# A change to a kernel

A Trainium2 kernel in raw Bass. Each change is traced through the code before it is run; then its result is given, and at the end why.

## The kernel

This version passes the check below. Parts that the changes do not touch are left out, as marked.

~~~python
from contextlib import ExitStack
import concourse.bass as bass
from concourse import mybir
ALU = mybir.AluOpType
ACT = mybir.ActivationFunctionType
AX = mybir.AxisListType
F32 = mybir.dt.float32
BF16 = mybir.dt.bfloat16
EPS = 1e-5
P = 128
def build(nc, x, ln_gamma, ln_beta, in_proj_w, conv_w, conv_b, x_proj_w, dt_proj_w, dt_proj_b, A_log, D,
          out_proj_w, centroids, ln_g, ln_b, w1, b1, w2, b2, out):
    B, L, DM = x.shape
    DI, NS = A_log.shape
    R = dt_proj_w.shape[1]
    K = conv_w.shape[1]
    E, F, _ = w1.shape
    TB = L // P
    NC = DI // P
    NF = F // P
    BC = 2 * NS
    PADL = K - 1
    EXPERTS = 8
    SCATTERS = 6
    LAG = 2
    AHEAD = 3
    GROUPS = (tuple(range(B - 1)), (B - 1,))
    NG = len(GROUPS)
    NT = [len(g) * TB + E - 1 for g in GROUPS]
    ROUNDS = [len(g) * TB for g in GROUPS]
    FIRST = [sum(NT[:g]) for g in range(NG + 1)]
# ... lines 32 to 38 left out
    with ctx:
        def sb(name, shape, dt=F32):
            return ctx.enter_context(nc.sbuf_tensor(name, shape, dt))
        def ps(name, shape, dt=F32):
            return ctx.enter_context(nc.psum_tensor(name, shape, dt))
        def sem(name):
            return ctx.enter_context(nc.semaphore(name))
# ... lines 46 to 55 left out
        ident = sb("ident", [P, P])
# ... lines 57 to 59 left out
        Aneg = sb("Aneg", [P, NC, NS])
        winT = sb("winT", [P, NC, K, P])
        wzT = sb("wzT", [P, DI])
        xpT = sb("xpT", [P, NC, 3 * BC + R])
        dtwT = sb("dtwT", [P, NC, P])
        woT = sb("woT", [P, NC, DM])
        w1T = w1_raw[:, :, :].rearrange("p (e j) d -> p e (j d)", e=E)
        w2T = w2_raw[:, :, :].rearrange("p e (j d) -> p e j d", j=NF)
        lnb_diag = sb("lnb_diag", [P, E, E])
        b1_split = sb("b1_split", [E, 3, F], BF16)
        b1_rows = sb("b1_rows", [3, E, F], BF16)
        ones16 = sb("ones16", [P, P], BF16)
        before32 = sb("before32", [P, P])
        before = sb("before", [P, P], BF16)
# ... lines 74 to 87 left out
        xres = [sb(f"xres{i}", [P, TB, DM]) for i in range(2)]
        hT = sb("hT", [P, PADL + L])
        room = sb("room", [P, 5, NC, L])
        u, uD, av, ww, lw = (room[:, i] for i in range(5))
# ... lines 92 to 148 left out
        hh = sb("hh", [P, NF, P])
        b1_sb = hh[0:E, :, :].rearrange("p j s -> p (j s)")
        b1_rest = hn[0:E, :]
        yg = xe
        res = base
# ... lines 154 to 156 left out
        psF = [ps(f"psF{i}", [P, 512]) for i in range(2)]
        psU = ps("psU", [P, 512])
        psD = ps("psD", [P, 512])
        x_tiles = [nc.dram_tensor(f"x_tiles{g}", [NT[g] * P, DM], F32).ap() for g in range(NG)]
        y_tiles = [nc.dram_tensor(f"y_tiles{g}", [NT[g] * P, DM], F32).ap() for g in range(NG)]
        b1_turn = nc.dram_tensor("b1_turn", [E, 3, F], BF16).ap()
        CHUNKS = [[(lo, min(lo + 4, NT[g])) for lo in range(0, NT[g], 4)] for g in range(NG)]
        S = {}
        for name in """vec_in win_in convw_in xp_in dtw_in wo_in alog_in b2_in w1_in w2_in
                ident_ok pick_ok pads_ok firstw_ok vecT_mm vec_ok tap_ok win_mm win_ok small_mm small_ok
                aexp_ok aneg_ok w1_mm w1_ok w2_mm w2_ok diag_ok b1_mm b1_split_ok b1_turn_in b1_rows_in w1g_ok b1_in
                ones_ok before_ok consts_ok zero_ok tiles_zero rank_ok
                hot16_ok rank_mm slot_ok te_ok xsT_mm xsT_ok up_mm relu_ok hh_mm hh_ok down_mm ys_ok gate_ok
                stat_ok xh_ok xres_ok hT_mm hT_ok conv_mm u_ok uD_ok z_mm zs_ok xp_mm rest_ok parts_ok
                dtlow_ok dt_mm av_ok rv_ok zz_ok ww_ok lw_ok nc_ok tv_ok dt_ok dtu_ok
                Bb_mm dBu_ok Cb_mm Cb_ok dA_ok h_ok hC_ok sum_mm
                yz_ok yzT_mm yzT_ok op_mm x1_ok nr_ok xe_ok base_ok xeT_mm xeT_ok aff_mm mx_ok gex_ok hot_ok
                hotT_mm hotT_ok b2_mm b2_ok res_ok
                vv_ok y_ok vv2_ok y2_ok lny_ok dve_chain""".split():
            S[name] = sem(name)
        x_in = [sem(f"x_in{b}") for b in range(B)]
        stored = [sem(f"stored{b}") for b in range(B)]
        scattered = [sem(f"scattered{g}") for g in range(NG)]
        y_stored = [sem(f"y_stored{g}") for g in range(NG)]
        gathered = [sem(f"gathered{b}") for b in range(B)]
        xs_in = [[sem(f"xs_in{g}_{i}") for i in range(len(CHUNKS[g]))] for g in range(NG)]
        def col(name, i=0):
            return vec[:, rows[name] + i:rows[name] + i + 1]
        FRONT = (("front_moments", 0), ("front_root", 1), ("front_norm", 2), ("front_turn", 3), ("front_conv0", 4),
                 ("front_conv1", 5), ("front_z", 6), ("front_silu", 6), ("front_xproj", 7), ("front_uD", 8),
                 ("front_low", 8), ("front_parts", 9), ("front_dt", 9), ("front_abs", 9), ("front_exp", 10),
                 ("front_rounding", 11), ("front_sub", 11), ("front_log", 11), ("front_add", 12),
                 ("front_dtu", 14), ("front_res", 15))
        TAIL = (("tail_turn", 0), ("tail_proj", 1), ("tail_moments", 2), ("tail_root", 3), ("tail_norm", 4),
                ("tail_xeT", 5), ("tail_base", 6), ("tail_aff", 6), ("tail_choose", 6), ("tail_gate", 7),
                ("tail_rank", 7), ("tail_hot", 7), ("tail_bias", 8))
        TAIL_SOON = (("tail_turn", 0), ("tail_proj", 1), ("tail_moments", 1), ("tail_root", 2), ("tail_norm", 2),
                     ("tail_xeT", 3), ("tail_base", 3), ("tail_aff", 4), ("tail_choose", 4), ("tail_gate", 5),
                     ("tail_rank", 5), ("tail_hot", 6), ("tail_bias", 7))
        LAST = 140
        agenda = [[] for _ in range(LAST + 1)]
        for b in range(1, B):
            for name, at in FRONT:
                agenda[NS * (b - 1) + at].append((name, b))
        routed = []
        for b in range(B):
            begin = NS * (b + 1) + (10 if b < B - 2 else 3 if b < B - 1 else 1)
            for name, at in TAIL if b < B - 2 else TAIL_SOON:
                agenda[begin + at].append((name, b))
                if name == "tail_rank":
                    for g in range(NG):
                        if b == GROUPS[g][-1]:
                            agenda[begin + at].append(("route", g))
                            blocks = [(b2, j) for b2 in GROUPS[g] for j in range(TB)]
                            for i, block_ in enumerate(blocks):
                                agenda[begin + at + i // SCATTERS].append(("scatter", block_))
                            routed.append(begin + at + (len(blocks) - 1) // SCATTERS)
                            agenda[routed[g]].append(("load_tiles", g))
        for e in range(E):
            agenda[EXPERTS + e].append(("turn_expert", e))
            agenda[EXPERTS + E + e // 3].append(("b1_shift", e))
            agenda[EXPERTS + E + 4 + e].append(("gamma_w1", e))
        agenda[EXPERTS + E + 3].append(("split_b1", 0))
        at = 0
        done = []
        for g in range(NG):
            begin, at = at, max(at, routed[g] + 2)
            for m in range(FIRST[g], FIRST[g + 1] + 1):
                if g and at == begin and m == FIRST[g]:
                    continue
                last = m == FIRST[g + 1]
                up = m if not last or g + 1 < NG and routed[g + 1] + 2 <= at else None
                agenda[at].insert(0 if at > NS * B else len(agenda[at]),
                                  ("tile", (up, m - 1 if m > FIRST[g] else None, at > NS * B)))
                at += 1
            done.append(at)
# ... lines 233 to 238 left out
        def first_late(d):
            return d == min(s[1][1] for a in agenda for s in a if s[0] == "tile" and s[1][2] and s[1][1] is not None)
        def steps(n, have):
            for name, i in agenda[n]:
                if name in have:
                    have[name](i)
        block = ctx.enter_context(nc.Block())
        @block.sync
        def _(sp_):
            def load_x(b):
                if b >= 2:
                    sp_.wait_ge(S["xh_ok"], b - 1)
                    sp_.wait_ge(S["xres_ok"], b - 1)
                sp_.dma_start(xt[b % 2][:, :, :], x[b].rearrange("(j p) d -> p j d", p=P)).then_inc(x_in[b], 16)
# ... lines 253 to 258 left out
            for name, v in (("ln_g", ln_g), ("ln_b", ln_b), ("cent", centroids)):
                sp_.dma_start(vec_rows[rows[name]:rows[name] + E, :], v).then_inc(S["vec_in"], 16)
            sp_.dma_start(b1_sb[:, :], b1).then_inc(S["b1_in"], 16)
            load_x(1)
            for e in range(E):
# ... lines 264 to 271 left out
            load_x(2)
            sp_.wait_ge(S["b1_split_ok"], 3)
            sp_.dma_start(b1_turn, b1_split[:, :, :]).then_inc(S["b1_turn_in"], 16)
            sp_.wait_ge(S["b1_turn_in"], 16)
            sp_.dma_start(b1_rows[:, :, :], b1_turn.rearrange("e i f -> i e f")).then_inc(S["b1_rows_in"], 16)
            load_x(3)
            def load_tiles(g):
                sp_.wait_ge(scattered[g], 16 * TB * len(GROUPS[g]))
                if g:
                    sp_.wait_ge(S["hC_ok"], B * NS)
                for (lo, hi), xs_ok in zip(CHUNKS[g], xs_in[g]):
                    sp_.dma_start(xs[g][:, lo:hi, :], x_tiles[g][lo * P:hi * P, :].rearrange("(i p) d -> p i d", p=P))\
                       .then_inc(xs_ok, 16)
            def store_tiles(g):
                for lo, hi in CHUNKS[g]:
                    sp_.wait_ge(S["ys_ok"], FIRST[g] + hi)
                    sp_.dma_start(y_tiles[g][lo * P:hi * P, :].rearrange("(i p) d -> p i d", p=P), ys[g][:, lo:hi, :])\
                       .then_inc(y_stored[g], 16)
# ... lines 290 to 293 left out
        def _(pe):
            def turn_weights_0():
                pe.wait_ge(S["ident_ok"], 2)
                pe.wait_ge(S["vec_in"], 16 * 8)
                pe.transpose(psF[0][:, 0:n_rows], vec_rows[:, :], ident[0:n_rows, 0:n_rows])\
                  .then_inc(S["vecT_mm"], 1)
                for c in range(NC):
                    pe.wait_ge(S["tap_ok"], K * (c + 1))
                    bank = (psU, psD)[c]
                    for k in range(K):
                        t = pe.transpose(bank[:, k * P:(k + 1) * P], win_tap[:, c, k, :], ident[:, :])
                    t.then_inc(S["win_mm"], 1)
                for c in range(NC):
                    t = pe.transpose(psF[1][:, c * P:(c + 1) * P], win_raw[:, NC + c, :], ident[:, :])
                t.then_inc(S["win_mm"], 1)
                pe.wait_ge(S["xp_in"], 16)
                pe.wait_ge(S["dtw_in"], 16)
                pe.wait_ge(S["wo_in"], 16)
                pe.wait_ge(S["vec_ok"], 1)
                pe.wait_ge(S["win_ok"], 1)
                for c in range(NC):
                    pe.transpose(psF[0][:, c * 64:c * 64 + R + BC], xp_raw[:, c * P:(c + 1) * P],
                                 ident[0:R + BC, 0:R + BC])
                    pe.transpose(psU[0:R, c * P:(c + 1) * P], dtw_raw[:, c, :], ident[:, :])
                for c in range(NC):
                    t = pe.transpose(psF[0][:, 128 + c * P:128 + (c + 1) * P], wo_raw[:, c * P:(c + 1) * P],
                                     ident[:, :])
                t.then_inc(S["small_mm"], 1)
            def turn_expert(e):
                pe.wait_ge(S["w1_in"], 16 * E)
                pe.wait_ge(S["w2_in"], 16 * E)
                if e == 0:
                    pe.wait_ge(S["u_ok"], 2 * 2)
                else:
                    pe.wait_ge(S["w1_ok"], e)
                for j in range(NF):
                    t = pe.transpose(psU[:, j * P:(j + 1) * P], w1_raw[:, e * NF + j, :], ident[:, :])
                t.then_inc(S["w1_mm"], 1)
                if e:
                    pe.wait_ge(S["w2_ok"], e)
                for j in range(NF):
                    t = pe.transpose(psD[:, j * P:(j + 1) * P], w2_raw[:, e, j * P:(j + 1) * P], ident[:, :])
                t.then_inc(S["w2_mm"], 1)
            def b1_shift(e):
                if e == 0:
                    pe.wait_ge(S["w1_ok"], E)
                    pe.wait_ge(S["diag_ok"], 1)
                    pe.wait_ge(S["b1_in"], 16)
                pe.matmul(psU[0:E, :], lnb_diag[:, e, :], w1T[:, e, :], start=(e == 0), stop=False)
                if e == E - 1:
                    pe.matmul(psU[0:E, :], ident[0:E, 0:E], b1_sb[:, :], start=False, stop=True)\
                      .then_inc(S["b1_mm"], 1)
            def front_turn(b):
                if b == 0:
                    pe.wait_ge(S["small_ok"], 4)
                elif b != 2:
                    pe.wait_ge(S["u_ok"], 2 * b)
                else:
                    pe.wait_ge(S["b1_split_ok"], 3)
                pe.wait_ge(S["xh_ok"], b + 1)
                for j in range(TB):
                    t = pe.transpose(psU[:, j * P:(j + 1) * P], xh[:, j, :], ident[:, :])
                t.then_inc(S["hT_mm"], 1)
            def front_conv(b, c):
                pe.wait_ge(S["hT_ok"], b + 1)
                if c == 0:
                    if b == 0:
                        pe.wait_ge(S["win_ok"], 2)
                        pe.wait_ge(S["pads_ok"], 1)
                    elif b != 2:
                        pe.wait_ge(S["u_ok"], 2 * b)
                    else:
                        pe.wait_ge(S["w2_ok"], E)
                bank = (psD, psU)[c]
                for k in range(K):
                    t = pe.matmul(bank[:, :], winT[:, c, k, :], hT[:, k:k + L], start=(k == 0), stop=(k == K - 1))
                t.then_inc(S["conv_mm"], 1)
            def front_z(b):
                for i in range(2):
                    if b == 0:
                        pe.wait_ge(S["small_ok"], 4)
                    else:
                        pe.wait_ge(S["rv_ok"], 2 * b)
                    if b >= 3:
                        pe.wait_ge(S["b2_ok"], b - 2)
                    for j in range(2):
                        t = pe.matmul(psF[i][:, j * DI:(j + 1) * DI],
                                      hT[:, PADL + (2 * i + j) * P:PADL + (2 * i + j + 1) * P], wzT[:, :],
                                      start=True, stop=True)
                    t.then_inc(S["z_mm"], 1)
            def front_xproj(b):
                pe.wait_ge(S["u_ok"], 2 * b + 2)
                pe.wait_ge(S["zs_ok"], 2 * b + 1)
                for c in range(NC):
                    t = pe.matmul(psF[0][0:3 * BC + R, :], xpT[:, c, :], u[:, c, :], start=(c == 0), stop=(c == NC - 1))
                t.then_inc(S["xp_mm"], 1)
            def front_dt(b):
                pe.wait_ge(S["dtlow_ok"], b + 1)
                pe.wait_ge(S["rest_ok"], b + 1)
                pe.wait_ge(S["zs_ok"], 2 * b + 2)
                for c in range(NC):
                    pe.matmul(psF[c][:, :], dtwT[3 * BC:3 * BC + R, c, :], dtlow[3 * BC:3 * BC + R, :],
                              start=True, stop=True).then_inc(S["dt_mm"], 1)
            def spread_B(n):
                b, s = divmod(n, NS)
                pe.wait_ge(S["parts_ok"], b + 1)
                if n:
                    pe.wait_ge(S["dBu_ok"], n)
                pe.matmul(psB[:, :], pick[:, s:s + 1].broadcast_to([3 * BC, P]), parts[b % 2][:, :], start=True, stop=True)\
                  .then_inc(S["Bb_mm"], 1)
            def spread_C(n):
                b, s = divmod(n, NS)
                if n:
                    pe.wait_ge(S["Cb_ok"], n)
                pe.matmul(psC[:, :], pick[:, NS + s:NS + s + 1].broadcast_to([3 * BC, P]), parts[b % 2][:, :], start=True, stop=True)\
                  .then_inc(S["Cb_mm"], 1)
            def add_up(src, first):
                for j in range(TB):
                    for c in range(NC):
                        t = pe.matmul(psY[:, j, c * P:(c + 1) * P], src[:, c, j * P:(j + 1) * P], ident[:, :],
                                      start=first and j % 2 == 0 and c == 0, stop=True, is_transpose=True,
                                      skip_group_check=True)
                return t
            def sum_state(n):
                b, s = divmod(n, NS)
                if s == 0:
                    if b:
                        pe.wait_ge(S["yz_ok"], b)
                    pe.wait_ge(S["uD_ok"], 2 * b + 2)
                    add_up(uD, True)
                pe.wait_ge(S["hC_ok"], n + 1)
                add_up(hC[n % AHEAD], False).then_inc(S["sum_mm"], 1)
            def tail_turn(b):
                pe.wait_ge(S["yz_ok"], b + 1)
                pe.wait_ge(S["rv_ok"], 2 * min(b + 3, B))
                if b:
                    pe.wait_ge(S["b2_ok"], b)
                for c in range(NC):
                    for j in range(TB):
                        t = pe.transpose(psF[c][:, j * P:(j + 1) * P], yz[:, j, c * P:(c + 1) * P], ident[:, :])
                    t.then_inc(S["yzT_mm"], 1)
            def tail_proj(b):
                pe.wait_ge(S["yzT_ok"], 2 * b + 2)
                for j in range(TB):
                    for c in range(NC):
                        t = pe.matmul(psF[0][:, j * DM:(j + 1) * DM], yzT[:, c, j * P:(j + 1) * P], woT[:, c, :],
                                      start=(c == 0), stop=(c == NC - 1))
                t.then_inc(S["op_mm"], 1)
            def tail_xeT(b):
                pe.wait_ge(S["xe_ok"], b + 1)
                for j in range(TB):
                    t = pe.transpose(psF[1][:, j * P:(j + 1) * P], xe[b][:, j, :], ident[:, :])
                t.then_inc(S["xeT_mm"], 1)
            def tail_aff(b):
                pe.wait_ge(S["xeT_ok"], b + 1)
                pe.wait_ge(S["x1_ok"], b + 1)
                for j in range(TB):
                    t = pe.matmul(psF[0][:, j * E:(j + 1) * E], xeT[:, j * P:(j + 1) * P],
                                  vec[:, rows["cent"]:rows["cent"] + E], start=True, stop=True)
                t.then_inc(S["aff_mm"], 1)
            def tail_rank(b):
                pe.wait_ge(S["hot16_ok"], b + 1)
                pe.wait_ge(S["ones_ok"], 1)
                pe.wait_ge(S["before_ok"], 3)
                for j in range(TB + 1):
                    for i in range(min(j, TB)):
                        t = pe.matmul(psF[0][:, j * E:(j + 1) * E], ones16[:, :], hot16[:, i, :],
                                      start=(i == 0), stop=(j == TB and i == TB - 1))
                    if j < TB:
                        pe.matmul(psF[0][:, j * E:(j + 1) * E], before[:, :], hot16[:, j, :],
                                  start=(j == 0), stop=True)
                t.then_inc(S["rank_mm"], 1)
            def tail_hot(b):
                pe.wait_ge(S["hot_ok"], b + 1)
                for j in range(TB):
                    t = pe.transpose(psF[1][0:E, j * P:(j + 1) * P], hot[b][:, j, :], ident[:, :])
                t.then_inc(S["hotT_mm"], 1)
            def tail_bias(b):
                pe.wait_ge(S["hotT_ok"], b + 1)
                pe.wait_ge(S["b2_in"], 16)
                pe.wait_ge(S["rank_ok"], b + 1)
                for j in range(TB):
                    t = pe.matmul(psF[0][:, j * DM:(j + 1) * DM], hotT[:, j * P:(j + 1) * P], b2_sb[:, :],
                                  start=True, stop=True)
                t.then_inc(S["b2_mm"], 1)
            expert = {}
            def take(m, late):
                g = 0 if m < FIRST[1] else 1
                i = m - FIRST[g]
                if i == 0:
# ... lines 484 to 495 left out
                elif m:
                    pe.wait_ge(S["relu_ok"], m)
                bank = psC if late else psU
                pe.transpose(bank[:, 0:P], xs[g][:, i, :], ident[:, :]).then_inc(S["xsT_mm"], 1)
                expert[m] = pe.value_load(te[g][0:1, i:i + 1], min_val=0, max_val=E - 1)
            def tile(step):
# ... lines 502 to 504 left out
                if d is not None:
                    pe.wait_ge(S["relu_ok"], d + 1)
                    if late:
                        pe.wait_ge(S["hh_ok"], d)
                    if d and (not late or first_late(d)):
                        pe.wait_ge(S["ys_ok"], d)
                    for j in range(NF):
                        t = pe.transpose(psD[:, j * P:(j + 1) * P], hn[:, j * P:(j + 1) * P], ident[:, :])
                    t.then_inc(S["hh_mm"], 1)
                if m is not None:
                    pe.wait_ge(S["xsT_ok"], m + 1)
                    if late:
                        pe.wait_ge(S["relu_ok"], m)
                    pe.matmul(psU[:, :], ones16[0:3, :], b1_rows[:, bass.ds(expert[m], 1), :],
                              start=True, stop=False)
                    pe.matmul(psU[:, :], xsT[:, :], w1T[:, bass.ds(expert[m], 1), :], start=False, stop=True)\
                      .then_inc(S["up_mm"], 1)
                if d is not None:
                    pe.wait_ge(S["hh_ok"], d + 1)
                    if late:
                        pe.wait_ge(S["dBu_ok"], B * NS)
                        pe.wait_ge(S["ys_ok"], d)
                    bank = psB if late else psD
                    for j in range(NF):
                        t = pe.matmul(bank[:, 0:DM], hh[:, j, :], w2T[:, bass.ds(expert[d], 1), j, :],
                                      start=(j == 0), stop=(j == NF - 1))
                    t.then_inc(S["down_mm"], 1)
            have = dict(tail_turn=tail_turn, tail_proj=tail_proj, tail_xeT=tail_xeT, tail_aff=tail_aff,
                        tail_rank=tail_rank, tail_hot=tail_hot, tail_bias=tail_bias, tile=tile, turn_expert=turn_expert,
                        b1_shift=b1_shift, front_turn=front_turn,
                        front_conv0=lambda b: front_conv(b, 0), front_conv1=lambda b: front_conv(b, 1), front_z=front_z, front_xproj=front_xproj, front_dt=front_dt)
            turn_weights_0()
            front_turn(0)
            front_conv(0, 0)
            front_conv(0, 1)
            front_z(0)
            front_xproj(0)
            front_dt(0)
            spread_B(0)
            spread_C(0)
            for n in range(LAST + 1):
                if n + 1 < B * NS:
                    spread_B(n + 1)
                if LAG <= n < B * NS and n % NS != LAG:
                    sum_state(n - LAG)
                if n + 1 < B * NS:
                    spread_C(n + 1)
                if n == B * NS:
                    for i in range(n - LAG, n):
                        sum_state(i)
                steps(n, have)
                if n < B * NS and n % NS == LAG:
                    sum_state(n - LAG)
        @block.scalar
        def _(act):
            for dst, src, name in (
                    (win_raw[:, :, :], in_proj_w.rearrange("(j p) d -> p j d", p=P), "win_in"),
                    (convw[:, :, :], conv_w.rearrange("(c p) k -> p c k", p=P), "convw_in"),
                    (xp_raw[:, :], x_proj_w, "xp_in"),
                    (dtw_raw[:, :, :], dt_proj_w.rearrange("(c p) r -> p c r", p=P), "dtw_in"),
                    (wo_raw[:, :], out_proj_w, "wo_in"),
                    (alog[:, :, :], A_log.rearrange("(c p) s -> p c s", p=P), "alog_in"),
                    (b2_sb[:, :], b2, "b2_in")):
                act.dma_start(dst, src).then_inc(S[name], 16)
            def weights_0():
# ... lines 570 to 574 left out
                for c in range(NC):
                    act.wait_ge(S["win_mm"], c + 1)
                    act.activation(winT[:, c, :, :].rearrange("p k e -> p (k e)"), (psU, psD)[c][:, :], ACT.Copy)\
                       .then_inc(S["win_ok"], 1)
                act.wait_ge(S["win_mm"], 3)
                act.activation(wzT[:, :], psF[1][:, 0:DI], ACT.Copy).then_inc(S["win_ok"], 1)
            def expert_weights(e):
                act.wait_ge(S["w1_mm"], e + 1)
                act.activation(w1T[:, e, :], psU[:, :], ACT.Copy).then_inc(S["w1_ok"], 1)
                act.wait_ge(S["w2_mm"], e + 1)
                act.activation(w2T[:, e, :, :].rearrange("p j d -> p (j d)"), psD[:, :], ACT.Copy)\
                   .then_inc(S["w2_ok"], 1)
            roots = [0]
            def root(v2, ln, y, v_ok, y_ok, b):
                act.wait_ge(v_ok, b + 1)
                roots[0] += 1
                act.activation(ln[:, :, :], v2[:, :, :], ACT.Ln).then_inc(S["lny_ok"], 1)
                act.wait_ge(S["lny_ok"], roots[0])
                act.activation(y[:, :, :], ln[:, :, :], ACT.Exp, scale=-0.5).then_inc(y_ok, 1)
            def front_root(b):
                root(vv, lny[0], yy, S["vv_ok"], S["y_ok"], b)
            def tail_root(b):
                root(vv2, lny[1], yy2, S["vv2_ok"], S["y2_ok"], b)
            def front_res(b):
                act.wait_ge(S["stat_ok"], b + 1)
                if b >= 2:
                    act.wait_ge(S["x1_ok"], b - 1)
                for j in range(TB):
                    t = act.activation(xres[b % 2][:, j, :], xt[b % 2][:, j, :], ACT.Identity,
                                       bias=sc2[:, j:j + 1], scale=sc1[:, j:j + 1])
                t.then_inc(S["xres_ok"], 1)
            def front_hT(b):
                act.wait_ge(S["hT_mm"], b + 1)
                if b == 0:
                    act.wait_ge(S["vec_ok"], 1)
                else:
                    act.wait_ge(S["z_mm"], 2 * b)
                act.activation(hT[:, PADL:], psU[:, :], ACT.Identity, bias=col("beta"), scale=col("gamma"))\
                   .then_inc(S["hT_ok"], 1)
            def front_silu(b):
                act.preload_act_table_set("silu_and_others")
                if b:
                    act.wait_ge(S["dtu_ok"], b)
                for c in range(NC):
                    act.wait_ge(S["conv_mm"], 2 * b + c + 1)
                    act.activation(u[:, c, :], (psD, psU)[c][:, :], ACT.Silu, bias=col("conv_b", c))\
                       .then_inc(S["u_ok"], 1)
                if b >= 2:
# ... lines 623 to 627 left out
                act.preload_act_table_set("natural_log_exp_and_others")
            def front_uD(b):
                if b:
                    act.wait_ge(S["sum_mm"], (b - 1) * NS + 1)
                act.wait_ge(S["u_ok"], 2 * b + 2)
                for c in range(NC):
                    act.activation(uD[:, c, :], u[:, c, :], ACT.Copy, scale=col("D", c))\
                       .then_inc(S["uD_ok"], 1)
            def front_abs(b):
                if b:
                    act.wait_ge(S["tv_ok"], b)
                if b >= 2:
                    act.wait_ge(S["dA_ok"], 2 * (b - 1) * NS)
                for c in range(NC):
                    act.wait_ge(S["dt_mm"], 2 * b + c + 1)
                    act.activation(av[:, c, :], psF[c][:, :], ACT.Abs, bias=col("dt_b", c)).then_inc(S["av_ok"], 1)
                    act.activation(dt[b % 2][:, c, :], psF[c][:, :], ACT.Relu, bias=col("dt_b", c))\
                       .then_inc(S["rv_ok"], 1)
            def front_exp(b):
                if b:
                    act.wait_ge(S["lw_ok"], b)
                act.wait_ge(S["av_ok"], 2 * b + 2)
                act.activation(zz[:, :, :], av[:, :, :], ACT.Exp, scale=-1.0).then_inc(S["zz_ok"], 1)
                act.wait_ge(S["zz_ok"], b + 1)
                act.wait_ge(S["parts_ok"], b + 1)
                act.activation(ww[:, :, :], zz[:, :, :], ACT.Copy, bias=1.0).then_inc(S["ww_ok"], 1)
            def front_log(b):
                if b:
                    act.wait_ge(S["dt_ok"], b)
                act.wait_ge(S["ww_ok"], b + 1)
                act.preload_act_table_set("natural_log")
                act.activation(lw[:, :, :], ww[:, :, :], ACT.Ln).then_inc(S["lw_ok"], 1)
                act.preload_act_table_set("natural_log_exp_and_others")
            def decay(n):
                b, s = divmod(n, NS)
                if s == 0:
                    act.wait_ge(S["dt_ok"], b + 1)
                if n == 0:
                    act.wait_ge(S["aneg_ok"], 1)
                if n >= AHEAD:
                    act.wait_ge(S["h_ok"], 2 * (n - AHEAD + 1))
                for c in range(NC):
                    act.activation(dA[n % AHEAD][:, c, :], dt[b % 2][:, c, :], ACT.Exp, scale=Aneg[:, c, s:s + 1])\
                       .then_inc(S["dA_ok"], 1)
            def copy_C(n):
                act.wait_ge(S["Cb_mm"], n + 1)
                if n >= AHEAD:
                    act.wait_ge(S["hC_ok"], n - AHEAD + 1)
                act.activation(Cb[n % AHEAD][:, :], psC[:, :], ACT.Copy).then_inc(S["Cb_ok"], 1)
            def tail_yzT(b):
                if b:
                    act.wait_ge(S["op_mm"], b)
                for c in range(NC):
                    act.wait_ge(S["yzT_mm"], 2 * b + c + 1)
                    act.activation(yzT[:, c, :], psF[c][:, :], ACT.Copy).then_inc(S["yzT_ok"], 1)
            def tail_xeT(b):
                act.wait_ge(S["xeT_mm"], b + 1)
                if b:
                    act.wait_ge(S["aff_mm"], b)
                act.activation(xeT[:, :], psF[1][:, :], ACT.Copy).then_inc(S["xeT_ok"], 1)
            def tail_base(b):
                act.wait_ge(S["nr_ok"], b + 1)
                act.wait_ge(S["x1_ok"], b + 1)
                for j in range(TB):
                    t = act.activation(base[b][:, j, :], x1[:, j, :], ACT.Identity, bias=nr[:, 1, j:j + 1],
                                       scale=nr[:, 0, j:j + 1])
                t.then_inc(S["base_ok"], 1)
            def tail_gate(b):
                act.wait_ge(S["mx_ok"], b + 1)
                act.activation(gex[:, :], mx[:, :], ACT.Exp, scale=-1.0).then_inc(S["gex_ok"], 1)
            def tail_hotT(b):
                act.wait_ge(S["hotT_mm"], b + 1)
                if b:
                    act.wait_ge(S["b2_mm"], b)
                act.activation(hotT[:, :], psF[1][0:E, :], ACT.Copy).then_inc(S["hotT_ok"], 1)
            def tile(step):
                m, d, late = step
                if m is not None:
                    act.wait_ge(S["xsT_mm"], m + 1)
                    if m:
                        act.wait_ge(S["up_mm"], m)
                    act.activation(xsT[:, :], (psC if late else psU)[:, 0:P], ACT.Copy).then_inc(S["xsT_ok"], 1)
                if d is not None and late:
                    act.wait_ge(S["hh_mm"], d + 1)
                    act.wait_ge(S["down_mm"], d)
                    act.activation(hh[:, :, :].rearrange("p j s -> p (j s)"), psD[:, :], ACT.Copy)\
                       .then_inc(S["hh_ok"], 1)
                if m is not None:
                    act.wait_ge(S["up_mm"], m + 1)
                    if m:
                        act.wait_ge(S["hh_mm"], m)
                    act.activation(hn[:, :], psU[:, :], ACT.Relu).then_inc(S["relu_ok"], 1)
                if d is not None:
                    g = 0 if d < FIRST[1] else 1
                    act.wait_ge(S["down_mm"], d + 1)
                    if g:
                        act.wait_ge(S["sum_mm"], B * NS)
                    act.activation(ys[g][:, d - FIRST[g], :], (psB if late else psD)[:, 0:DM], ACT.Copy).then_inc(S["ys_ok"], 1)
            def store(b):
                act.wait_ge(S["res_ok"], b + 1)
                act.dma_start(out[b].rearrange("(j p) d -> p j d", p=P), res[b][:, :, :]).then_inc(stored[b], 16)
            have = dict(tail_turn=tail_yzT, tail_root=tail_root, tail_xeT=tail_xeT, tail_base=tail_base,
                        tail_gate=tail_gate, tail_hot=tail_hotT, tile=tile, store=store, turn_expert=expert_weights,
                        front_root=front_root, front_res=front_res, front_turn=front_hT,
                        front_silu=front_silu, front_abs=front_abs, front_exp=front_exp,
                        front_log=front_log, front_uD=front_uD)
            weights_0()
            front_root(0)
            front_res(0)
            front_hT(0)
            front_silu(0)
            front_abs(0)
            front_exp(0)
            front_log(0)
            front_uD(0)
            decay(0)
            copy_C(0)
# ... lines 745 to 754 left out
        def _(dve):
            chain = [0]
            def link(t):
                chain[0] += 1
                t.then_inc(S["dve_chain"], 1)
                dve.wait_ge(S["dve_chain"], chain[0])
            def weights_0():
                dve.memset(hT[:, 0:PADL], 0.0).then_inc(S["pads_ok"], 1)
                for e in range(E):
                    t = dve.memset(firstw[:, :, e:e + 1], float(E - e))
# ... lines 765 to 772 left out
                dve.memset(ones16[:, :], 1.0).then_inc(S["ones_ok"], 1)
                link(dve.memset(lnb_diag[:, :, :], 0.0))
                dve.wait_ge(S["win_in"], 16)
                dve.wait_ge(S["convw_in"], 16)
                for c in range(NC):
                    for k in range(K):
                        dve.tensor_scalar(win_tap[:, c, k, :], win_raw[:, c, :], convw[:, c, k:k + 1], None, ALU.mult)\
                           .then_inc(S["tap_ok"], 1)
                dve.wait_ge(S["vec_ok"], 1)
                dve.tensor_copy(lnb_diag[:, :, :].rearrange("p a b -> p (a b)")[:, 0:E * E:E + 1],
                                vec[:, rows["ln_b"]:rows["ln_b"] + E]).then_inc(S["diag_ok"], 1)
                dve.wait_ge(S["aexp_ok"], 1)
                dve.tensor_scalar(Aneg[:, :, :], Aneg[:, :, :], -1.0, None, ALU.mult).then_inc(S["aneg_ok"], 1)
            def weights_1():
                dve.wait_ge(S["pick_ok"], 1 + 3)
                dve.tensor_copy(pick[:, :], pick32[:, :])\
                   .then_inc(S["pick_ok"], 1)
                dve.wait_ge(S["before_ok"], 2)
                dve.tensor_copy(before[:, :], before32[:, :]).then_inc(S["before_ok"], 1)
                dve.wait_ge(S["small_mm"], 1)
                xp = psF[0][:, 0:NC * 64].rearrange("p (c r) -> p c r", c=NC)
                for i in range(3):
                    t = dve.tensor_copy(xpT[:, :, i * BC:(i + 1) * BC], xp[:, :, R:R + BC])
                t.then_inc(S["small_ok"], 1)
                dve.tensor_copy(xpT[:, :, 3 * BC:3 * BC + R], xp[:, :, 0:R]).then_inc(S["small_ok"], 1)
                dve.tensor_copy(dtwT[3 * BC:3 * BC + R, :, :].rearrange("p c d -> p (c d)"), psU[0:R, 0:NC * P])\
                   .then_inc(S["small_ok"], 1)
                dve.tensor_copy(woT[:, :, :].rearrange("p c d -> p (c d)"), psF[0][:, 128:128 + NC * P])\
                   .then_inc(S["small_ok"], 1)
            def split_b1(_):
                dve.wait_ge(S["b1_mm"], 1)
                dve.tensor_copy(b1_split[:, 0, :], psU[0:E, :]).then_inc(S["b1_split_ok"], 1)
                dve.wait_ge(S["b1_split_ok"], 1)
                link(dve.tensor_tensor(b1_rest[:, :], psU[0:E, :], b1_split[:, 0, :], ALU.subtract))
                dve.tensor_copy(b1_split[:, 1, :], b1_rest[:, :]).then_inc(S["b1_split_ok"], 1)
                dve.wait_ge(S["b1_split_ok"], 2)
                link(dve.tensor_tensor(b1_rest[:, :], b1_rest[:, :], b1_split[:, 1, :], ALU.subtract))
                dve.tensor_copy(b1_split[:, 2, :], b1_rest[:, :]).then_inc(S["b1_split_ok"], 1)
            def gamma_w1(e):
                dve.tensor_scalar(w1T[:, e, :], w1T[:, e, :], col("ln_g", e), None, ALU.mult)\
                   .then_inc(S["w1g_ok"], 1)
            def moments(src, st, m, v2, ok):
                for j in range(TB):
                    t = dve.bn_stats(st[:, j, :], src[:, j, :])
                link(t)
                for j in range(TB):
                    t = dve.bn_aggr(m[:, j, :], st[:, j, :])
                link(t)
                link(dve.tensor_scalar(v2[:, 0, :], m[:, :, 1], EPS, None, ALU.add))
                dve.scalar_tensor_tensor(out=v2[:, 1, :], in0=v2[:, 0, :], scalar=EPS, in1=m[:, :, 1],
                                         op0=ALU.mult, op1=ALU.add).then_inc(ok, 1)
            def newton(v2, y, r2):
                link(dve.tensor_tensor(r2[:, :, :], y[:, :, :], y[:, :, :], ALU.mult))
                link(dve.tensor_tensor(r2[:, :, :], r2[:, :, :], v2[:, :, :], ALU.mult))
                link(dve.tensor_scalar(r2[:, :, :], r2[:, :, :], -0.5, 1.5, ALU.mult, ALU.add))
                link(dve.tensor_tensor(r2[:, :, :], r2[:, :, :], y[:, :, :], ALU.mult))
            def front_moments(b):
                dve.wait_ge(x_in[b], 16)
                moments(xt[b % 2], bst, mv, vv, S["vv_ok"])
            def front_norm(b):
                dve.wait_ge(S["y_ok"], b + 1)
                newton(vv, yy, rs)
# ... lines 835 to 840 left out
                for j in range(TB):
                    t = dve.tensor_scalar(xh[:, j, :], xt[b % 2][:, j, :], mv[:, j, 0:1], rs[:, 1, j:j + 1],
                                          ALU.subtract, ALU.mult)
                t.then_inc(S["xh_ok"], 1)
            def front_low(b):
                dve.wait_ge(S["xp_mm"], b + 1)
                if b:
# ... lines 848 to 853 left out
                link(dve.tensor_copy(parts[b % 2][:, :], psF[0][0:3 * BC, :]))
                dve.tensor_tensor(rest[:, :], psF[0][0:3 * BC, :], parts[b % 2][:, :], ALU.subtract)\
                   .then_inc(S["rest_ok"], 1)
            def front_parts(b):
                pt = parts[b % 2]
                dve.wait_ge(S["rest_ok"], b + 1)
                dve.tensor_copy(pt[BC:2 * BC, :], rest[BC:2 * BC, :])
                link(dve.tensor_copy(pt[2 * BC:3 * BC, :], rest[2 * BC:3 * BC, :]))
                link(dve.tensor_tensor(rest[2 * BC:3 * BC, :], rest[2 * BC:3 * BC, :], pt[2 * BC:3 * BC, :],
                                       ALU.subtract))
                dve.tensor_copy(pt[2 * BC:3 * BC, :], rest[2 * BC:3 * BC, :]).then_inc(S["parts_ok"], 1)
            def front_rounding(b):
                dve.wait_ge(S["ww_ok"], b + 1)
                dve.scalar_tensor_tensor(out=zz[:, :, :].rearrange("p c t -> p (c t)"),
                                         in0=ww[:, :, :].rearrange("p c t -> p (c t)"), scalar=-1.0,
                                         in1=zz[:, :, :].rearrange("p c t -> p (c t)"), op0=ALU.add, op1=ALU.subtract)\
                   .then_inc(S["nc_ok"], 1)
            def inject(n):
                b, s = divmod(n, NS)
                if s == 0:
                    dve.wait_ge(S["dtu_ok"], b + 1)
                dve.wait_ge(S["Bb_mm"], n + 1)
                if n >= 2:
                    dve.wait_ge(S["h_ok"], 2 * (n - 1))
                dve.tensor_tensor(dBu[n % 2][:, :, :], dtu[b % 2][:, :, :],
                                  psB[:, :].unsqueeze(1).broadcast_to([P, NC, L]), ALU.mult).then_inc(S["dBu_ok"], 1)
            def scan(n):
                dve.wait_ge(S["dBu_ok"], n + 1)
                if n >= AHEAD:
                    dve.wait_ge(S["hC_ok"], n - AHEAD + 1)
                for c in range(NC):
                    dve.wait_ge(S["dA_ok"], 2 * n + c + 1)
                    dve.tensor_tensor_scan(hs[n % AHEAD][:, c, :], dA[n % AHEAD][:, c, :], dBu[n % 2][:, c, :], 0.0,
                                           ALU.mult, ALU.add).then_inc(S["h_ok"], 1)
            def tail_yz(b):
                dve.wait_ge(S["sum_mm"], (b + 1) * NS)
                if b:
                    dve.wait_ge(S["yzT_mm"], 2 * b)
                for i in range(2):
                    t = dve.tensor_tensor(yz[:, 2 * i:2 * i + 2, :], psY[:, 2 * i:2 * i + 2, :],
                                          zs[b % 2][:, 2 * i:2 * i + 2, :], ALU.mult)
                t.then_inc(S["yz_ok"], 1)
            def tail_x1(b):
                dve.wait_ge(S["op_mm"], b + 1)
                dve.wait_ge(S["xres_ok"], b + 1)
                if b:
                    dve.wait_ge(S["base_ok"], b)
                if b:
                    dve.wait_ge(S["xe_ok"], b)
                dve.tensor_tensor(x1[:, :, :].rearrange("p j d -> p (j d)"), psF[0][:, :],
                                  xres[b % 2][:, :, :].rearrange("p j d -> p (j d)"), ALU.add).then_inc(S["x1_ok"], 1)
                dve.wait_ge(S["x1_ok"], b + 1)
                moments(x1, bst2, mv2, vv2, S["vv2_ok"])
            def tail_norm(b):
# ... lines 908 to 916 left out
                for j in range(TB):
                    t = dve.tensor_scalar(xe[b][:, j, :], x1[:, j, :], mv2[:, j, 0:1], rs2[:, 1, j:j + 1],
                                          ALU.subtract, ALU.mult)
                t.then_inc(S["xe_ok"], 1)
            def tail_choose(b):
# ... lines 922 to 938 left out
            def tail_gate(b):
                dve.wait_ge(S["gex_ok"], b + 1)
                g = gate[b]
                link(dve.tensor_scalar(g[:, :], gex[:, :], 1.0, None, ALU.add))
                dve.reciprocal(g[:, :], g[:, :]).then_inc(S["gate_ok"], 1)
# ... lines 944 to 978 left out
            def tail_b2(b):
                dve.wait_ge(S["b2_mm"], b + 1)
                dve.wait_ge(S["base_ok"], b + 1)
                dve.wait_ge(S["gate_ok"], b + 1)
                for j in range(TB):
                    t = dve.scalar_tensor_tensor(out=base[b][:, j, :], in0=psF[0][:, j * DM:(j + 1) * DM],
                                                 scalar=gate[b][:, j:j + 1], in1=base[b][:, j, :],
                                                 op0=ALU.mult, op1=ALU.add)
                t.then_inc(S["b2_ok"], 1)
            def tile(step):
                _, d, late = step
                if d is not None and not late:
                    dve.wait_ge(S["hh_mm"], d + 1)
                    if d:
                        dve.wait_ge(S["down_mm"], d)
                    dve.tensor_copy(hh[:, :, :].rearrange("p j s -> p (j s)"), psD[:, :]).then_inc(S["hh_ok"], 1)
            def finish(b):
                dve.wait_ge(gathered[b], 16 * TB)
                dve.wait_ge(S["b2_ok"], b + 1)
                for j in range(TB):
                    t = dve.scalar_tensor_tensor(out=res[b][:, j, :], in0=yg[b][:, j, :],
                                                 scalar=gate[b][:, j:j + 1], in1=base[b][:, j, :],
                                                 op0=ALU.mult, op1=ALU.add)
                t.then_inc(S["res_ok"], 1)
# ... lines 1003 to 1026 left out
        def _(pool):
            pool.memset(ident[:, :], 0.0).then_inc(S["ident_ok"], 1)
            pool.memset(pick32[:, :], 0.0).then_inc(S["pick_ok"], 1)
            pool.wait_ge(S["ident_ok"], 1)
# ... lines 1031 to 1040 left out
            flat = "p c t -> p (c t)"
            def front_sub(b):
                pool.wait_ge(S["nc_ok"], b + 1)
                pool.wait_ge(S["rv_ok"], 2 * b + 2)
                pool.tensor_tensor(dt[b % 2][:, :, :].rearrange(flat), dt[b % 2][:, :, :].rearrange(flat),
                                   zz[:, :, :].rearrange(flat), ALU.subtract).then_inc(S["tv_ok"], 1)
            def front_add(b):
                pool.wait_ge(S["tv_ok"], b + 1)
                pool.wait_ge(S["lw_ok"], b + 1)
                pool.tensor_tensor(dt[b % 2][:, :, :].rearrange(flat), dt[b % 2][:, :, :].rearrange(flat),
                                   lw[:, :, :].rearrange(flat), ALU.add).then_inc(S["dt_ok"], 1)
            def front_dtu(b):
                pool.wait_ge(S["dt_ok"], b + 1)
                pool.wait_ge(S["u_ok"], 2 * b + 2)
                if b >= 2:
                    pool.wait_ge(S["dBu_ok"], (b - 1) * NS)
                pool.tensor_tensor(dtu[b % 2][:, :, :].rearrange(flat), dt[b % 2][:, :, :].rearrange(flat),
                                   u[:, :, :].rearrange(flat), ALU.mult).then_inc(S["dtu_ok"], 1)
            def read_out(n):
                pool.wait_ge(S["Cb_ok"], n + 1)
                pool.wait_ge(S["h_ok"], 2 * n + 2)
                if n >= AHEAD:
                    pool.wait_ge(S["sum_mm"], n - AHEAD + 1)
                pool.tensor_tensor(hC[n % AHEAD][:, :, :], hs[n % AHEAD][:, :, :],
                                   Cb[n % AHEAD][:, :].unsqueeze(1).broadcast_to([P, NC, L]), ALU.mult)\
                    .then_inc(S["hC_ok"], 1)
# ... lines 1067 to 1077 left out
            def gather(b):
                g = [b in group for group in GROUPS].index(True)
                pool.wait_ge(y_stored[g], 16 * len(CHUNKS[g]))
                pool.wait_ge(scattered[g], 16 * TB * len(GROUPS[g]))
                for j in range(TB):
                    pool.indirect_dma_start(
                        out=yg[b][:, j, :], out_offset=None, in_=y_tiles[g],
                        in_offset=bass.IndirectOffsetOnAxis(ap=slot[b][:, j:j + 1], axis=0))\
                        .then_inc(gathered[b], 16)
# ... lines 1087 to 1095 left out
_INS = ['L0_attn_x', 'L0_attn_ln_gamma', 'L0_attn_ln_beta', 'L0_attn_in_proj_w', 'L0_attn_conv_w', 'L0_attn_conv_b',
# ... lines 1097 to 1099 left out
_OUTS = [((4, 512, 128), 'float32')]
def kernel(**inputs):
# ... lines 1102 to 1107 left out
    for name in _INS:
        a = _np.ascontiguousarray(inputs[name])
        arrays[f"in_{name}_dram"] = a
        args.append(nc.dram_tensor(f"in_{name}_dram", a.shape, _mybir.dt.from_np(a.dtype), kind="ExternalInput").ap())
    for i, (shape, dtype) in enumerate(_OUTS):
        dt = _mybir.dt.from_np(_np.dtype(dtype))
        args.append(nc.dram_tensor(f"out_{i}_dram", shape, dt, kind="ExternalOutput").ap())
# ... lines 1115 to 1119 left out
~~~

## The check

Each version is built for the chip and then run in the instruction-level simulator with its race detector on. The run must end, and the outputs must be finite and agree with the reference within bounds. A version can fail by a data race, a semaphore race, a deadlock, NaN or inf, wrong values, a read of memory that it has not written, or a refusal by the build. The simulator fills memory that was never written with NaN and refuses most reads of bytes that still belong to an earlier tile. The race detector takes semaphore waits and drains, with what follows from them, as order. Queue order serves between TensorE's matmuls and transposes, except in the row-tile case below; on another engine it does not order a compute instruction's write after an earlier compute instruction's read, whatever the distance. It also counts as data races, when nothing orders them, two engines on one PSUM bank and 32-partition quadrant, reads included; two matmuls from different row tiles of one tiling mode into one bank and quadrant; and two Pool instructions in which different Q7 cores both read or both write the same 16 partitions, the cores being counted from each operand's start partition. A wait on an engine's compute instruction covers its earlier compute instructions. Most reads of SBUF or PSUM bytes last written under another tensor's name are refused, padding included.

## Change 1, to the kernel above

~~~diff
--- before.py
+++ after.py
@@ -182,11 +182,11 @@
         xs_in = [[sem(f"xs_in{g}_{i}") for i in range(len(CHUNKS[g]))] for g in range(NG)]
         def col(name, i=0):
             return vec[:, rows[name] + i:rows[name] + i + 1]
-        FRONT = (("front_moments", 0), ("front_root", 1), ("front_norm", 2), ("front_turn", 3), ("front_conv0", 4),
-                 ("front_conv1", 5), ("front_z", 6), ("front_silu", 6), ("front_xproj", 7), ("front_uD", 8),
-                 ("front_low", 8), ("front_parts", 9), ("front_dt", 9), ("front_abs", 9), ("front_exp", 10),
-                 ("front_rounding", 11), ("front_sub", 11), ("front_log", 11), ("front_add", 12),
-                 ("front_dtu", 14), ("front_res", 15))
+        FRONT = (("front_moments", 0), ("front_root", 0), ("front_norm", 1), ("front_turn", 2), ("front_conv0", 3),
+                 ("front_conv1", 4), ("front_conv2", 5), ("front_conv3", 6), ("front_z", 7), ("front_silu", 7),
+                 ("front_xproj", 8), ("front_uD", 9), ("front_low", 9), ("front_parts", 10), ("front_dt", 10),
+                 ("front_abs", 10), ("front_exp", 11), ("front_rounding", 12), ("front_sub", 12),
+                 ("front_log", 12), ("front_add", 13), ("front_dtu", 14), ("front_res", 15))
         TAIL = (("tail_turn", 0), ("tail_proj", 1), ("tail_moments", 2), ("tail_root", 3), ("tail_norm", 4),
                 ("tail_xeT", 5), ("tail_base", 6), ("tail_aff", 6), ("tail_choose", 6), ("tail_gate", 7),
                 ("tail_rank", 7), ("tail_hot", 7), ("tail_bias", 8))
@@ -200,7 +200,7 @@
                 agenda[NS * (b - 1) + at].append((name, b))
         routed = []
         for b in range(B):
-            begin = NS * (b + 1) + (10 if b < B - 2 else 3 if b < B - 1 else 1)
+            begin = NS * (b + 1) + (11 if b < B - 2 else 3 if b < B - 1 else 1)
             for name, at in TAIL if b < B - 2 else TAIL_SOON:
                 agenda[begin + at].append((name, b))
                 if name == "tail_rank":
@@ -354,9 +354,10 @@
                 for j in range(TB):
                     t = pe.transpose(psU[:, j * P:(j + 1) * P], xh[:, j, :], ident[:, :])
                 t.then_inc(S["hT_mm"], 1)
-            def front_conv(b, c):
-                pe.wait_ge(S["hT_ok"], b + 1)
-                if c == 0:
+            def front_conv(b, c, half):
+                if half == 0:
+                    pe.wait_ge(S["hT_ok"], b + 1)
+                if c == half == 0:
                     if b == 0:
                         pe.wait_ge(S["win_ok"], 2)
                         pe.wait_ge(S["pads_ok"], 1)
@@ -364,10 +365,11 @@
                         pe.wait_ge(S["u_ok"], 2 * b)
                     else:
                         pe.wait_ge(S["w2_ok"], E)
-                bank = (psD, psU)[c]
-                for k in range(K):
-                    t = pe.matmul(bank[:, :], winT[:, c, k, :], hT[:, k:k + L], start=(k == 0), stop=(k == K - 1))
-                t.then_inc(S["conv_mm"], 1)
+                for k in range(half * K // 2, (half + 1) * K // 2):
+                    t = pe.matmul((psD, psU)[c][:, :], winT[:, c, k, :], hT[:, k:k + L],
+                                  start=(k == 0), stop=(k == K - 1))
+                if half:
+                    t.then_inc(S["conv_mm"], 1)
             def front_z(b):
                 for i in range(2):
                     if b == 0:
@@ -532,11 +534,14 @@
             have = dict(tail_turn=tail_turn, tail_proj=tail_proj, tail_xeT=tail_xeT, tail_aff=tail_aff,
                         tail_rank=tail_rank, tail_hot=tail_hot, tail_bias=tail_bias, tile=tile, turn_expert=turn_expert,
                         b1_shift=b1_shift, front_turn=front_turn,
-                        front_conv0=lambda b: front_conv(b, 0), front_conv1=lambda b: front_conv(b, 1), front_z=front_z, front_xproj=front_xproj, front_dt=front_dt)
+                        front_conv0=lambda b: front_conv(b, 0, 0), front_conv1=lambda b: front_conv(b, 0, 1),
+                        front_conv2=lambda b: front_conv(b, 1, 0), front_conv3=lambda b: front_conv(b, 1, 1),
+                        front_z=front_z, front_xproj=front_xproj, front_dt=front_dt)
             turn_weights_0()
             front_turn(0)
-            front_conv(0, 0)
-            front_conv(0, 1)
+            for c in range(NC):
+                front_conv(0, c, 0)
+                front_conv(0, c, 1)
             front_z(0)
             front_xproj(0)
             front_dt(0)
~~~

### Trace

1. Diff, hunk by hunk.
- FRONT: root moves 1 to 0, norm 2 to 1, turn 3 to 2, and the convolution becomes four steps at 3, 4, 5, 6 (banks psD, psD, psU, psU). z and silu move 6 to 7, xproj to 8, uD and low to 9, parts, dt and abs to 10, exp to 11, rounding, sub and log to 12, add to 13. dtu and res stay at 14 and 15.
- Tail `begin` for b < B-2: offset 10 becomes 11.
- `front_conv(b, c, half)`: the hT_ok wait is kept for half 0, the bank wait for c == half == 0. Taps are split 0-1 and 2-3, and conv_mm is incremented at half 1.
- The `have` map gets front_conv2 and front_conv3, and the prologue calls both halves.

2. Sizes. `_OUTS` gives B=4, L=512, DM=128, so TB=4. `bank[:, k * P:(k + 1) * P]` with a copy of the full 512 columns gives K=4. `dt_mm` per c and two psF banks fit NC=2. pt[2*BC:3*BC] on at most 128 partitions with quadrant starts fits BC=32, so NS=16.

3. Tap split. `range(half * K // 2, (half + 1) * K // 2)` gives 0,1 for half 0 and 2,3 for half 1. Tap 0 has start, tap 3 has stop. No other matmul uses psD between steps 3 and 4 of b=1 (turn_expert starts at step 8), and psU is not touched between steps 5 and 6. For b=3 the steps are 35 to 38, before the first tile. The skill page on PSUM says matmuls without first_mm add where the bit is set, so the group survives being spread over two steps. conv_mm still rises once per c: values 2b+1 and 2b+2, matching `act.wait_ge(S["conv_mm"], 2 * b + c + 1)`.

4. Removed hT_ok wait in half 1. PE is in order and half 0 has already waited for hT_ok b+1, so the same engine has seen it. psU in c=1 was last read by front_hT, which is the instruction that increments hT_ok. That closes the bank hand-over.

5. front_root at step 0, same step as front_moments. ACT waits vv_ok b+1 from DVE's moments. For b=1 at step 0 DVE runs moments(1) without needing ACT's root(1), so no cycle arises from that pair. front_norm one step later waits y_ok. Part of front_norm is left out.

6. Tail shift. b=0: begin = 16+11 = 27. `pe.wait_ge(S["rv_ok"], 2 * min(b + 3, B))` wants 6, produced by front_abs(2) at step 16+10 = 26, before 27. b=1: begin = 43, wants 8, from front_abs(3) at 32+10 = 42. The shift keeps that order. front_z(3) at step 39 waits b2_ok 1, from tail_bias(0) at step 35. tail_bias(1) falls at 51, the same step as tail_turn(2) at 48+3; agenda order appends b=1 first, so PE issues bias(1), then waits b2_ok 2 for turn(2). This holds.

7. Expert preparation against FRONT for b=2. Agenda entries: turn_expert(e) at 8+e, b1_shift(e) at 8+E+e//3, split_b1 at 8+E+3. FRONT for b=2 is now: front_turn at 16+2 = 18 (it was 19), conv0 at 19 (it was 20). Question: is b1_shift finished in PE order before front_turn(2)?

8. Value of E. The shape lines are not printed, so it is bounded from the passing code. front_turn(2) used to sit at step 19 and waits b1_split_ok 3. The FRONT loop appends before the expert loop, so b1_shift(E-1) had to be at 18 or earlier: 8+E+(E-1)//3 ≤ 18 holds for E ≤ 8 and fails for E=9 (19). The split is placed at 8+E+3, directly after shift steps of e//3 = 0,1,2, which is the tight layout for E = 7 or 8; a four-expert kernel would leave a gap there. EXPERTS+E = 16 with E=8 also puts the shifts at the start of sequence 2. E=8 is the natural reading, though it is an inference.

9. With E=8: shifts e=0,1,2 at step 16, e=3,4,5 at 17, e=6,7 at 18. split_b1 at 19. Agenda[18] is filled in this order: front_turn(2) from the loop over b, then later b1_shift(6), b1_shift(7). `steps` runs the list in order, and nothing printed re-sorts it (only tile steps are inserted at the front, and only late).

10. PE at step 18 therefore first reaches front_turn(2): b == 2, so `pe.wait_ge(S["b1_split_ok"], 3)`. That semaphore is raised only by split_b1's three copies on DVE, after `dve.wait_ge(S["b1_mm"], 1)`. b1_mm is raised only in b1_shift(E-1), `.then_inc(S["b1_mm"], 1)`, which is e=7 and stands behind front_turn(2) in PE's own stream. PE waits for DVE, DVE waits for PE.

11. Could another path release it? `b1_mm` has no other increment in the printed lines, and turn_expert only raises w1_mm and w2_mm. The former order had front_turn(2) at 19, one step after the last shift, which is why the same wait was met. The one-step advance removes exactly that margin. DVE's own position does not matter, since its split can never start.

12. Remaining place: front_conv(2) at 19 waits `w2_ok` E, produced from turn_expert(7) at step 15. This is met, but PE never gets there.

13. Forecast: the split accumulation, the tail shift and the dropped waits hold. The cycle front_turn(2) → b1_split_ok → b1_mm → b1_shift(7) is certain on every schedule if E is 7 or 8, and stops PE at step 18. The only doubt is the inferred E. Deadlock is expected first.

Verdict before the run: it deadlocks (chance of passing: 7 in 100).

### Result

The version deadlocked.

~~~text
DeadlockException: Deadlock detected!
simulate(): machine quiescent with 5 timeline(s) still parked — deadlock:
  Core 0: DVE waits for PE, PE waits for DVE.
  Core 0: DVE is stuck at I-4733 (EventSemaphore, just before kernel.py:883): Bb_mm (Sem177) is 20 and must be >= 21. PE I-603 (Matmult, kernel.py:404) would add 1, but comes 26 instructions after I-574, where PE is stuck; 43 more instructions would add to it.
  Core 0: PE is stuck at I-574 (EventSemaphore, just before kernel.py:355): b1_split_ok (Sem129) is 0 and must be >= 3. DVE I-4742 (TensorCopy, kernel.py:809) would add 1, but comes 5 instructions after I-4733, where DVE is stuck; 2 more instructions would add to it.
  Core 0: SP is stuck at I-92 (DMACopy, kernel.py:274): b1_split_ok (Sem129) is 0 and must be >= 3. DVE I-4742 (TensorCopy, kernel.py:809) would add 1, but comes 5 instructions after I-4733, where DVE is stuck; 2 more instructions would add to it.
  Core 0: ACT is stuck at I-3586 (EventSemaphore, just before kernel.py:617): hT_mm (Sem156) is 2 and must be >= 3. PE I-578 (Matmult, kernel.py:355) would add 1, but comes 4 instructions after I-574, where PE is stuck; 1 more instruction would add to it.
  Core 0: PL is stuck at I-5728 (EventSemaphore, just before kernel.py:1069): h_ok (Sem182) is 38 and must be >= 40. DVE I-4738 (TensorScalarPtr, kernel.py:891) would add 1, but comes 3 instructions after I-4733, where DVE is stuck; 89 more instructions would add to it.
~~~

## Trying a fix

Step 10 names the cycle: PE I-574 is `front_turn(2)`, with `b1_split_ok` 0 of 3. Step 11 misses DVE I-4733: `inject(20)` needs `spread_B(20)`, PE step 19, before I-4742 can split. Shifts must end at step 17 and `split_b1` move to 18.

~~~diff
--- before.py
+++ after.py
@@ -215,7 +215,7 @@
         for e in range(E):
             agenda[EXPERTS + e].append(("turn_expert", e))
-            agenda[EXPERTS + E + e // 3].append(("b1_shift", e))
+            agenda[EXPERTS + E + e // 4].append(("b1_shift", e))
             agenda[EXPERTS + E + 4 + e].append(("gamma_w1", e))
-        agenda[EXPERTS + E + 3].append(("split_b1", 0))
+        agenda[EXPERTS + E + 2].append(("split_b1", 0))
         at = 0
         done = []
~~~

With E = 8 the shifts run at steps 16 and 17, so `b1_mm` rises before `front_turn(2)`. DVE step 18 needs only `spread_B(19)`, which PE issues before that turn; the message shows DVE already past step 18. `gamma_w1` still follows the split, and psU keeps its waits. The remaining risk is a later fault in the shifted FRONT or tail steps, some resting on left-out lines, that this deadlock hid. Passing is likely. Chance of passing: 85 in 100.

The patched version passed the check.

The run confirms both moves together, by simulator only (not run on a chip). They cure the fault and keep the change; each step now carries four shifts. "Shifts must end at step 17" is false: step 18 ahead of `front_turn(2)` would do. "needs only `spread_B(19)`" is too narrow: scan(18) waits `dA_ok` and `hC_ok`, the split `b1_mm`. DVE's step order rests on left-out lines. Untried: `EXPERTS = 7`.

## Why change 1 failed

The deciding rule comes from the code and message: an engine runs its stream in order, so an increment that stands behind a wait in that stream, or that needs work standing behind it, cannot release that wait. In the passing kernel front_turn(2) sat one step after the last shift, and PE issued spread_B(20) before it. At step 18 its wait stands ahead of b1_shift(6), b1_shift(7) and spread_B(20), and the split at DVE's step 19 needs all three. The Trainium skill's page on debugging hangs lists unsatisfiable waits as a cause, so a chip would hang too (not run).

The trace in hindsight. The forecast of a deadlock was right; steps 9 and 10 decided it.

Step 11 is right that the split can never start in this version, so DVE's position does not change that outcome. It is false that the advance removes "exactly that margin": it also puts the wait ahead of spread_B(20). The split sits at DVE's step 19 behind inject(20), so putting the shifts ahead of front_turn(2) would not have been enough. The patched version moves the split as well.

Step 13 is false: "certain on every schedule if E is 7 or 8". With E = 7 the shifts fall at 15, 16 and 17 and the split at 18. PE has then issued b1_shift(6) and spread_B(19) before its wait, so this loop does not form.

Step 10 names `b1_mm` as what DVE lacks. That edge exists, but DVE was parked earlier, on `Bb_mm`, an edge the trace never listed.

Steps 8 and 9 rested on an inferred E. The stop with `Bb_mm` at 20 places PE at step 18 and supports 8. The 43 further `Bb_mm` increments, after the one from I-603, confirm B * NS = 64.

To carry over. When an agenda entry that waits on another engine is moved earlier, compare its new step with the producer's step. Check also which per-step hand-overs, and which entries appended later to the same step, the producer needs first.
